# Last batch tile of the DLRM tower: uniform 64-sample pieces, a new PSUM home for the last layer-2 output, and a reordered tail on the tensor, scalar and vector engines

A Trainium2 kernel in raw Bass, reviewed for correctness before it was run.

## The reference

~~~python
import numpy as np
import jax
import jax.numpy as jnp
def _softmax(x, axis=-1):
    return jax.nn.softmax(x, axis=axis)
def _gelu(x):
    return jax.nn.gelu(x, approximate=True)
def _silu(x):
    return jax.nn.silu(x)
def _sigmoid(x):
    return jax.nn.sigmoid(x)
def _layernorm(x, axis=-1, eps=1e-05):
    m = jnp.mean(x, axis=axis, keepdims=True)
    v = jnp.var(x, axis=axis, keepdims=True)
    return (x - m) / jnp.sqrt(v + eps)
def _scatter_add(tgt, idx, src, axis=0):
    return tgt.at[idx].add(src)
def _segment_sum(src, seg, n):
    return jax.ops.segment_sum(src, seg, n)
kernel_name = 'mk_dlrm_tower_d1_rec_r8_90fccf'
def setup_inputs(seed: int=0):
    np.random.seed(seed)
    _w = jnp.asarray
    def _rec_inputs():
        import jax
        import jax.numpy as jnp
        _tk = jax.random.key(seed)
        ids = jnp.stack([jax.random.randint(jax.random.fold_in(_tk, 200 + f), (512,), 0, v, jnp.int32) for f, v in enumerate([1250, 1000, 1250, 1250, 12500, 1250, 125000, 1000, 12500, 1250, 1250, 1250, 12500, 1000, 12500, 12500, 1000, 12500, 1250, 1000, 1250, 1000, 12500, 1000, 1250, 1000])], axis=1)
        tbl_0 = 0.05 * jax.random.normal(jax.random.fold_in(_tk, 500 + 0), (1250, 128), jnp.float32)
        tbl_1 = 0.05 * jax.random.normal(jax.random.fold_in(_tk, 500 + 1), (1000, 128), jnp.float32)
        tbl_2 = 0.05 * jax.random.normal(jax.random.fold_in(_tk, 500 + 2), (1250, 128), jnp.float32)
        tbl_3 = 0.05 * jax.random.normal(jax.random.fold_in(_tk, 500 + 3), (1250, 128), jnp.float32)
        tbl_4 = 0.05 * jax.random.normal(jax.random.fold_in(_tk, 500 + 4), (12500, 128), jnp.float32)
        tbl_5 = 0.05 * jax.random.normal(jax.random.fold_in(_tk, 500 + 5), (1250, 128), jnp.float32)
        tbl_6 = 0.05 * jax.random.normal(jax.random.fold_in(_tk, 500 + 6), (125000, 128), jnp.float32)
        tbl_7 = 0.05 * jax.random.normal(jax.random.fold_in(_tk, 500 + 7), (1000, 128), jnp.float32)
        tbl_8 = 0.05 * jax.random.normal(jax.random.fold_in(_tk, 500 + 8), (12500, 128), jnp.float32)
        tbl_9 = 0.05 * jax.random.normal(jax.random.fold_in(_tk, 500 + 9), (1250, 128), jnp.float32)
        tbl_10 = 0.05 * jax.random.normal(jax.random.fold_in(_tk, 500 + 10), (1250, 128), jnp.float32)
        tbl_11 = 0.05 * jax.random.normal(jax.random.fold_in(_tk, 500 + 11), (1250, 128), jnp.float32)
        tbl_12 = 0.05 * jax.random.normal(jax.random.fold_in(_tk, 500 + 12), (12500, 128), jnp.float32)
        tbl_13 = 0.05 * jax.random.normal(jax.random.fold_in(_tk, 500 + 13), (1000, 128), jnp.float32)
        tbl_14 = 0.05 * jax.random.normal(jax.random.fold_in(_tk, 500 + 14), (12500, 128), jnp.float32)
        tbl_15 = 0.05 * jax.random.normal(jax.random.fold_in(_tk, 500 + 15), (12500, 128), jnp.float32)
        tbl_16 = 0.05 * jax.random.normal(jax.random.fold_in(_tk, 500 + 16), (1000, 128), jnp.float32)
        tbl_17 = 0.05 * jax.random.normal(jax.random.fold_in(_tk, 500 + 17), (12500, 128), jnp.float32)
        tbl_18 = 0.05 * jax.random.normal(jax.random.fold_in(_tk, 500 + 18), (1250, 128), jnp.float32)
        tbl_19 = 0.05 * jax.random.normal(jax.random.fold_in(_tk, 500 + 19), (1000, 128), jnp.float32)
        tbl_20 = 0.05 * jax.random.normal(jax.random.fold_in(_tk, 500 + 20), (1250, 128), jnp.float32)
        tbl_21 = 0.05 * jax.random.normal(jax.random.fold_in(_tk, 500 + 21), (1000, 128), jnp.float32)
        tbl_22 = 0.05 * jax.random.normal(jax.random.fold_in(_tk, 500 + 22), (12500, 128), jnp.float32)
        tbl_23 = 0.05 * jax.random.normal(jax.random.fold_in(_tk, 500 + 23), (1000, 128), jnp.float32)
        tbl_24 = 0.05 * jax.random.normal(jax.random.fold_in(_tk, 500 + 24), (1250, 128), jnp.float32)
        tbl_25 = 0.05 * jax.random.normal(jax.random.fold_in(_tk, 500 + 25), (1000, 128), jnp.float32)
        _rk = jax.random.fold_in(_tk, 7)
        r_dense_features = -0.000520686 + 1.00062 * jax.random.normal(jax.random.fold_in(_rk, 101), (512, 128), jnp.float32)
        W_top1 = 0.0405887 * jax.random.normal(jax.random.fold_in(_tk, 801), (607, 512), jnp.float32)
        W_top2 = 0.0441942 * jax.random.normal(jax.random.fold_in(_tk, 802), (512, 256), jnp.float32)
        W_top3 = 0.0625 * jax.random.normal(jax.random.fold_in(_tk, 803), (256, 1), jnp.float32)
        b_top1 = jnp.zeros((512,), jnp.float32)
        b_top2 = jnp.zeros((256,), jnp.float32)
        return (r_dense_features, ids, tbl_0, tbl_1, tbl_2, tbl_3, tbl_4, tbl_5, tbl_6, tbl_7, tbl_8, tbl_9, tbl_10, tbl_11, tbl_12, tbl_13, tbl_14, tbl_15, tbl_16, tbl_17, tbl_18, tbl_19, tbl_20, tbl_21, tbl_22, tbl_23, tbl_24, tbl_25, W_top1, b_top1, W_top2, b_top2, W_top3)
    r_dense_features, ids, tbl_0, tbl_1, tbl_2, tbl_3, tbl_4, tbl_5, tbl_6, tbl_7, tbl_8, tbl_9, tbl_10, tbl_11, tbl_12, tbl_13, tbl_14, tbl_15, tbl_16, tbl_17, tbl_18, tbl_19, tbl_20, tbl_21, tbl_22, tbl_23, tbl_24, tbl_25, W_top1, b_top1, W_top2, b_top2, W_top3 = _rec_inputs()
    def _L0_rec_setup():
        import jax, jax.numpy as jnp
        import numpy as np
        NUM_SPARSE = 26
        EMBED_DIM = 128
        BATCH = 2048
        key = jax.random.key(seed)
        k1, k2 = jax.random.split(key)
        dense_features = jax.random.normal(k1, (BATCH, EMBED_DIM), dtype=jnp.float32)
        sparse_features = jax.random.normal(k2, (BATCH, NUM_SPARSE, EMBED_DIM), dtype=jnp.float32)
        return {'dense_features': dense_features, 'sparse_features': sparse_features}
    _L0_rec_all = _L0_rec_setup()
    _L0_rec_in = {k: v for k, v in _L0_rec_all.items() if k in ()}
    del _L0_rec_all
    return {'r_dense_features': r_dense_features, 'ids': ids, 'tbl_0': tbl_0, 'tbl_1': tbl_1, 'tbl_2': tbl_2, 'tbl_3': tbl_3, 'tbl_4': tbl_4, 'tbl_5': tbl_5, 'tbl_6': tbl_6, 'tbl_7': tbl_7, 'tbl_8': tbl_8, 'tbl_9': tbl_9, 'tbl_10': tbl_10, 'tbl_11': tbl_11, 'tbl_12': tbl_12, 'tbl_13': tbl_13, 'tbl_14': tbl_14, 'tbl_15': tbl_15, 'tbl_16': tbl_16, 'tbl_17': tbl_17, 'tbl_18': tbl_18, 'tbl_19': tbl_19, 'tbl_20': tbl_20, 'tbl_21': tbl_21, 'tbl_22': tbl_22, 'tbl_23': tbl_23, 'tbl_24': tbl_24, 'tbl_25': tbl_25, 'W_top1': W_top1, 'b_top1': b_top1, 'W_top2': W_top2, 'b_top2': b_top2, 'W_top3': W_top3}
def reference(r_dense_features, ids, tbl_0, tbl_1, tbl_2, tbl_3, tbl_4, tbl_5, tbl_6, tbl_7, tbl_8, tbl_9, tbl_10, tbl_11, tbl_12, tbl_13, tbl_14, tbl_15, tbl_16, tbl_17, tbl_18, tbl_19, tbl_20, tbl_21, tbl_22, tbl_23, tbl_24, tbl_25, W_top1, b_top1, W_top2, b_top2, W_top3):
    import jax
    import jax.numpy as jnp
    def _L0_rec_ref(dense_features, sparse_features):
        import jax, jax.numpy as jnp
        import numpy as np
        NUM_SPARSE = 26
        EMBED_DIM = 128
        BATCH = 2048
        F = NUM_SPARSE + 1
        combined = jnp.concatenate([dense_features[:, None, :], sparse_features], axis=1)
        interactions = jnp.einsum('bfd,bgd->bfg', combined, combined)
        iu, ju = jnp.triu_indices(F, k=1)
        interactions_flat = interactions[:, iu, ju]
        return jnp.concatenate([dense_features, interactions_flat], axis=1)
    e = jnp.stack([tbl_0[ids[:, 0]], tbl_1[ids[:, 1]], tbl_2[ids[:, 2]], tbl_3[ids[:, 3]], tbl_4[ids[:, 4]], tbl_5[ids[:, 5]], tbl_6[ids[:, 6]], tbl_7[ids[:, 7]], tbl_8[ids[:, 8]], tbl_9[ids[:, 9]], tbl_10[ids[:, 10]], tbl_11[ids[:, 11]], tbl_12[ids[:, 12]], tbl_13[ids[:, 13]], tbl_14[ids[:, 14]], tbl_15[ids[:, 15]], tbl_16[ids[:, 16]], tbl_17[ids[:, 17]], tbl_18[ids[:, 18]], tbl_19[ids[:, 19]], tbl_20[ids[:, 20]], tbl_21[ids[:, 21]], tbl_22[ids[:, 22]], tbl_23[ids[:, 23]], tbl_24[ids[:, 24]], tbl_25[ids[:, 25]]], axis=1)
    z = _L0_rec_ref(r_dense_features, e)
    z = z.reshape(z.shape[0], -1)
    h = jnp.concatenate([z, r_dense_features], axis=1)
    h = jnp.maximum(h @ W_top1 + b_top1, 0.0)
    h = jnp.maximum(h @ W_top2 + b_top2, 0.0)
    y = h @ W_top3
    return y
_drawn_inputs = setup_inputs
def setup_inputs(seed=0):
    import zlib
    import numpy as np
    out = dict(_drawn_inputs(seed))
    spreads = {'b_top1': (0.0, 0.1), 'b_top2': (0.0, 0.1)}
    factors = {}
    for name, (base, spread) in spreads.items():
        noise = np.random.default_rng([zlib.crc32(name.encode()), seed]).standard_normal(out[name].shape)
        drawn = base * np.exp(spread * noise) if base else spread * noise
        out[name] = jnp.asarray(drawn.astype(out[name].dtype))
    for name, factor in factors.items():
        out[name] = (out[name] * factor).astype(out[name].dtype)
    return out
~~~

## The kernel before

This version passed the check below.

~~~python
from contextlib import ExitStack
import numpy as np
import concourse.bass as bass
from concourse import mybir
F32 = mybir.dt.float32
F32R = mybir.dt.float32r
I32 = mybir.dt.int32
I16 = mybir.dt.int16
ALU = mybir.AluOpType
ACT = mybir.ActivationFunctionType
TABLES = 26
FEATURES = TABLES + 1
SLOTS = 32
COLUMNS = 14
PAIR_PARTS = 4
HOT_GROUPS = ((0,), (2, 3), (1, 7), (13, 16), (19, 21), (23, 25))
GROUP_PARTS = (10, 10, 8, 8, 8, 8)
HOT = tuple(i for group in HOT_GROUPS for i in group)
HOT_PARTS = tuple(parts for group, parts in zip(HOT_GROUPS, GROUP_PARTS) for i in group)
GATHERED = tuple(i for i in range(TABLES) if i not in HOT)
PIECE_PARTS = 4
def group_cuts(g):
    if g == 0:
        return ((0, 2), (2, 4), (6, 4))
    return tuple((c, min(PIECE_PARTS, GROUP_PARTS[g] - c)) for c in range(0, GROUP_PARTS[g], PIECE_PARTS))
PIECES_HOT = [(g, t, c, count) for g in range(len(HOT_GROUPS)) for c, count in group_cuts(g) for t in range(len(HOT_GROUPS[g]))]
PARTS = [(g, c) for g in range(len(HOT_GROUPS)) for c in range(GROUP_PARTS[g])]
UNIT, BLOCK = 32, 64
TOGETHER = 4
UNITS_PER_TILE = 4
GROUPS = 3
SINGLE = len(GATHERED) - GROUPS * TOGETHER
PASSES = 1 + UNITS_PER_TILE
GATHERS = SINGLE + UNITS_PER_TILE * GROUPS
TURN_BEHIND = {(1, 4): 0, (1, 9): 1, (2, 3): 2, (2, 7): 3, (3, 3): 4, (3, 7): 5, (4, 3): 6, (4, 7): 7, (5, 3): 8, (5, 7): 9}
LOW_BEHIND = ((0, 1), (0, 3), (0, 5), (0, 7), (0, 9), (1, 0), (1, 2), (1, 4), (1, 5), (1, 7), (1, 9), (2, 0), (2, 2), (2, 5), (2, 7), (3, 0), (3, 2), (3, 5), (3, 7), (4, 0), (4, 2), (4, 5), (4, 7), (5, 0), (5, 2))
WARM = (4, 3)
FEATURE_OF = (0, *(1 + i for i in HOT), *(1 + i for i in GATHERED))
def pair_places():
    for k in range(4):
        for g in range(SLOTS):
            for i in range(PAIR_PARTS):
                c = 4 * i + k
                if g >= FEATURES or c >= COLUMNS:
                    yield 32 * k + g, i, None, False
                elif c + 1 <= g <= c + 13:
                    yield 32 * k + g, i, (c, g), False
                elif c + COLUMNS < FEATURES and g != c + COLUMNS:
                    yield 32 * k + g, i, (min(g, c + COLUMNS), max(g, c + COLUMNS)), True
                else:
                    yield 32 * k + g, i, None, False
FREE_ROWS = ((27, 5, 0, 4), (59, 5, 0, 4), (91, 5, 0, 3), (64, 64, 3, 1), (123, 5, 0, 3))
def dense_places():
    return [(p, i) for row, rows, part, parts in FREE_ROWS for i in range(part, part + parts) for p in range(row, row + rows)]
def pieces():
    whole = [(n * BLOCK, BLOCK) for n in range(7)]
    return whole + [(7 * BLOCK, UNIT), (7 * BLOCK + UNIT, UNIT)]
PIECES = pieces()
def sample_order():
    return [first + (2 * h + a) * (size // 4) + q for first, size in PIECES for q in range(size // 4) for a in range(2) for h in range(2)]
def pieces_through(sample):
    return sum(first + count <= sample for first, count in PIECES)
def pass_of(u):
    return PASSES * (u // UNITS_PER_TILE) + 1 + u % UNITS_PER_TILE
def dlrm_program(nc, ids, gathered_tables, hot_ids, hot_tables, dense_t, dense_f, w_pairs, w_dense, w2, columns, last_rows, late_rows, y):
    dim, batch = dense_f.shape
    P = 128
    tiles, units, blocks = batch // P, batch // UNIT, batch // BLOCK
    tile_blocks, quads = P // BLOCK, BLOCK // 4
    hidden1, hidden2 = w_pairs.shape[2], w2.shape[1]
    n1, n2 = hidden1 // P, hidden2 // P
    n_hot, n_groups, n_pieces = len(HOT), len(HOT_GROUPS), len(PIECES_HOT)
    piece_ring, ids_ring, rows_ring, hot_ring = 8, 3, 9, 8
    passes = tiles * PASSES
    widest = max(GROUPS, SINGLE)
    assert hidden1 == 512 and 1 + n_hot + len(GATHERED) == FEATURES
    with ExitStack() as ctx:
        def sbuf(name, shape, dt=F32):
            return ctx.enter_context(nc.sbuf_tensor(name, shape, dt))
        def psum(name, shape):
            return ctx.enter_context(nc.psum_tensor(name, shape, F32))
        def sem(name):
            return ctx.enter_context(nc.semaphore(name))
        ids_sb = sbuf("ids_sb", [P, tiles + 1, GATHERS], I32)
        row_at = sbuf("row_at", [P, tiles, GATHERS], I32)
        rows = sbuf("rows", [P, rows_ring, widest, dim])
        dense_sb = sbuf("dense_sb", [P, batch])
        features_t = sbuf("features_t", [P, batch // 2, SLOTS, 2])
        pairs = sbuf("pairs", [P, 2, 2, PAIR_PARTS, P])
        late_sb = sbuf("late_sb", [P, PAIR_PARTS], I32)
        w_pairs_sb = sbuf("w_pairs_sb", [P, PAIR_PARTS, hidden1])
        w_dense_sb = sbuf("w_dense_sb", [P, 2, hidden1])
        w2_sb = sbuf("w2_sb", [P, n1, hidden2])
        b1_sb = sbuf("b1_sb", [P, n1])
        last_rows_sb = sbuf("last_rows_sb", [P, 2, hidden2])
        hidden1_t = sbuf("hidden1_t", [P, n1, P])
        biased2 = sbuf("biased2", [P, hidden2])
        weighed2 = sbuf("weighed2", [P, 2, hidden2])
        ones = sbuf("ones", [1, P])
        y_columns = sbuf("y_columns", [P, tiles])
        y_rows = sbuf("y_rows", [tiles, P])
        ident = sbuf("ident", [P, P])
        row_ids = sbuf("row_ids", [P, 2, max(GROUP_PARTS)])
        hot_ids_sb = sbuf("hot_ids_sb", [P, ids_ring, 2, batch], I16)
        table_sb = sbuf("table_sb", [P, piece_ring, PIECE_PARTS * dim])
        table_hi = sbuf("table_hi", [P, piece_ring, PIECE_PARTS * dim], F32R)
        table_lo = sbuf("table_lo", [P, piece_ring, PIECE_PARTS * dim], F32R)
        one_hot = sbuf("one_hot", [P, hot_ring, 2, batch], F32R)
        turn_ps = psum("turn_ps", [P, 2, 512])
        gram_ps = psum("gram_ps", [P, 2, quads, 2 * SLOTS])
        layer1_ps = psum("layer1_ps", [P, 512])
        layer2_ps = psum("layer2_ps", [P, 512])
        first_ids_in, ids_in, dense_in, rows_found = sem("first_ids_in"), sem("ids_in"), sem("dense_in"), sem("rows_found")
        hot_ids_in = [sem(f"hot_ids_in{g}") for g in range(n_groups)]
        piece_in = [sem(f"piece_in{q}") for q in range(n_pieces)]
        weights_in, pair_weights_in, dense_weights_in = sem("weights_in"), sem("pair_weights_in"), sem("dense_weights_in")
        w_summed, w_joined = sem("w_summed"), sem("w_joined")
        slots_zeroed, pairs_zeroed = sem("slots_zeroed"), sem("pairs_zeroed")
        ones_made = sem("ones_made")
        ident_zeroed, ident_made, row_ids_made = sem("ident_zeroed"), sem("ident_made"), sem("row_ids_made")
        hi_made, hi_banked, lo_made, one_hot_made = sem("hi_made"), sem("hi_banked"), sem("lo_made"), sem("one_hot_made")
        part_used, hot_placed, last_placed = sem("part_used"), sem("hot_placed"), sem("last_placed")
        dense_joined = [sem(f"dense_joined{t}") for t in range(tiles)]
        rows_in = [sem(f"rows_in{p}") for p in range(passes)]
        last_rows_in = sem("last_rows_in")
        turned, placed = sem("turned"), sem("placed")
        dense_placed = sem("dense_placed")
        gram_done, pairs_act, pairs_dve, folded = sem("gram_done"), sem("pairs_act"), sem("pairs_dve"), sem("folded")
        layer1_done, layer1_out = sem("layer1_done"), sem("layer1_out")
        layer2_done, layer2_biased = sem("layer2_done"), sem("layer2_biased")
        y_out, y_turned, y_copied, y_stored = sem("y_out"), sem("y_turned"), sem("y_copied"), sem("y_stored")
        n_other_loads = 4
        n_w_runs = sum(d == 0 or dense_places()[d - 1] != (p - 1, i) for d, (p, i) in enumerate(dense_places()[:dim]))
        first_gathered = 1 + n_hot
        def samples_of(p):
            t, h = p // PASSES, p % PASSES - 1
            return (t * P, P) if h < 0 else (t * P + h * UNIT, UNIT)
        def gathers_of(p):
            return SINGLE if p % PASSES == 0 else GROUPS
        def tables_of(p):
            return SINGLE if p % PASSES == 0 else GROUPS * TOGETHER
        def pass_columns(p):
            first, size = samples_of(p)
            at = first_gathered if size == P else first_gathered + SINGLE
            return features_t[:, first // 2:(first + size) // 2, at:at + tables_of(p), :]
        def turned_pass(p):
            first, size = samples_of(p)
            return turn_ps[:, p % 2, 0:tables_of(p) * size].rearrange("p (s b two) -> p b s two", two=2, b=size // 2)
        last_turned = turn_ps[:, passes % 2, 0:UNIT * TOGETHER]
        def pair_block(n, j, k):
            count = len(range(k, COLUMNS, 4))
            first, size = PIECES[n]
            nq = size // 4
            b = first % P + nq * j
            at = FEATURES * (j % 2)
            src = gram_ps[32 * j:32 * j + FEATURES, n % 2, 0:nq, at:at + 2 * COLUMNS].rearrange("p q (h c) -> p h c q", h=2)
            return pairs[32 * k:32 * k + FEATURES, first // P % 2, :, 0:count, b:b + nq], src[:, :, k:k + 4 * (count - 1) + 1:4, :]
        def quadrants_of_act(n):
            return (0,) if n == 7 else (0, 1)
        def hot_bank(g, t):
            return gram_ps[:, g % 2, t * quads // 2:(t + 1) * quads // 2, :].rearrange("p q c -> p (q c)")
        hi_banks = [layer1_ps[:, :], layer2_ps[:, :]]
        def row_id(g, c):
            return row_ids[:, int(GROUP_PARTS[g] != GROUP_PARTS[-1]), c:c + 1]
        def tables_through(g):
            return sum(len(group) for group in HOT_GROUPS[:g + 1])
        def hot_table(g, t):
            return tables_through(g) - len(HOT_GROUPS[g]) + t
        def parts_through(g, c):
            return PARTS.index((g, c)) + 1
        def piece_uses(q):
            g, t, first, count = PIECES_HOT[q]
            return parts_through(g, first + count - 1)
        def pieces_of(g):
            return [q for q, piece in enumerate(PIECES_HOT) if piece[0] == g]
        def piece_columns(of, q, c=None):
            g, t, first, count = PIECES_HOT[q]
            span = slice(0, count * dim) if c is None else slice((c - first) * dim, (c - first + 1) * dim)
            return of[:, q % piece_ring, span]
        def piece_with(g, t, c):
            return [q for q, (pg, pt, first, count) in enumerate(PIECES_HOT) if (pg, pt) == (g, t) and first <= c < first + count][0]
        def one_hot_at(g, c):
            return one_hot[:, PARTS.index((g, c)) % hot_ring, :, :]
        layer1_at = [layer1_ps[:, m * P:(m + 1) * P] for m in range(n1)]
        layer2_at = [layer2_ps[:, h * hidden2:(h + 1) * hidden2] for h in range(2)]
        spare = gram_ps[:, 1, quads // 2:quads // 2 + 2, :].rearrange("p q c -> p (q c)")
        last_layer1_at = [layer1_ps[:, 0:P], turn_ps[:, 0, 0:P], turn_ps[:, 1, 0:P], spare]
        y_rows_at = layer1_ps[0:tiles, P:2 * P]
        def piece_in_memory(q):
            g, t, first, count = PIECES_HOT[q]
            at = (sum(HOT_PARTS[:hot_table(g, t)]) + first) * dim
            return hot_tables[:, at:at + count * dim]
        with nc.Block() as block:
            @block.sync
            def _(sp):
                def load_hot_ids(g):
                    first, size = hot_table(g, 0), len(HOT_GROUPS[g])
                    if g >= ids_ring:
                        sp.wait_ge(one_hot_made, parts_through(g - ids_ring, GROUP_PARTS[g - ids_ring] - 1))
                    sp.dma_start(hot_ids_sb[:, g % ids_ring, 0:size, :], hot_ids[:, first:first + size, :]).then_inc(hot_ids_in[g], 16)
                def load_piece(q):
                    if q >= piece_ring:
                        sp.wait_ge(lo_made, q - piece_ring + 1)
                    sp.dma_start(piece_columns(table_sb, q), piece_in_memory(q)).then_inc(piece_in[q], 16)
                sp.dma_start(ids_sb[:, 0:2, :], ids[:, 0:2, :]).then_inc(first_ids_in, 16)
                for q in pieces_of(0):
                    load_piece(q)
                for g in range(1, n_groups):
                    load_hot_ids(g)
                    for q in pieces_of(g):
                        load_piece(q)
                    if g == 1:
                        sp.dma_start(ids_sb[:, 2:, :], ids[:, 2:, :]).then_inc(ids_in, 16)
                    if g == 3:
                        sp.dma_start(w_dense_sb[:, :, :], w_dense).then_inc(dense_weights_in, 16)
                        sp.dma_start(dense_sb[:, :], dense_f).then_inc(dense_in, 16)
                        sp.dma_start(w_pairs_sb[:, :, :], w_pairs).then_inc(pair_weights_in, 16)
                sp.dma_start(w2_sb[:, :, :], w2.rearrange("(c p) n -> p c n", p=P)).then_inc(weights_in, 16)
                sp.dma_start(last_rows_sb[:, :, :], last_rows.broadcast_to([P, 2, hidden2])).then_inc(weights_in, 16)
                sp.dma_start(b1_sb[:, :], columns).then_inc(weights_in, 16)
                sp.dma_start(late_sb[:, :], late_rows).then_inc(weights_in, 16)
                def join_dense(t):
                    at = 0
                    for row, rows_, part, parts in FREE_ROWS:
                        sp.dma_start(pairs[row:row + rows_, t % 2, 0, part:part + parts, :],
                                     dense_t[at:at + rows_ * parts, t * P:(t + 1) * P].rearrange("(i r) b -> r i b", i=parts)
                                     ).then_inc(dense_joined[t], 16)
                        at += rows_ * parts
                sp.wait_ge(w_summed, 1)
                sp.wait_ge(pair_weights_in, 16)
                for d, (p, i) in enumerate(dense_places()[:dim]):
                    if d == 0 or dense_places()[d - 1] != (p - 1, i):
                        run = 1
                        while d + run < dim and dense_places()[d + run] == (p + run, i):
                            run += 1
                        sp.dma_start(w_pairs_sb[p:p + run, i, :], w_dense_sb[d:d + run, 0, :]).then_inc(w_joined, 16)
                sp.wait_ge(pairs_zeroed, 1)
                join_dense(0)
                join_dense(1)
                for t in range(tiles - 2):
                    sp.wait_ge(layer1_done, (t + 1) * n1)
                    join_dense(t + 2)
                sp.wait_ge(y_copied, 1)
                sp.dma_start(y.rearrange("(t p) o -> t (p o)", p=P), y_rows[:, :]).then_inc(y_stored, 16)
                sp.wait_ge(y_stored, 16)
            @block.gpsimd
            def _(pool):
                nc.gpsimd.memset(ident[:, :], 0.0).then_inc(ident_zeroed, 1)
                for kind, parts in enumerate((GROUP_PARTS[-1], max(GROUP_PARTS))):
                    nc.gpsimd.iota(row_ids[:, kind, 0:parts], pattern=[[1, parts]], base=0, channel_multiplier=parts,
                                   allow_small_or_imprecise_dtypes=True).then_inc(row_ids_made, 1)
                pool.wait_ge(ident_zeroed, 1)
                nc.gpsimd.affine_select(out=ident[:, :], in_=ident[:, :], compare_op=ALU.not_equal, fill=1.0,
                                        base=0, pattern=[[-1, P]], channel_multiplier=1).then_inc(ident_made, 1)
                nc.gpsimd.memset(features_t[:, batch // 4:, FEATURES:SLOTS, :], 0.0).then_inc(slots_zeroed, 1)
                nc.gpsimd.memset(pairs[:, :, 1, :, :], 0.0).then_inc(pairs_zeroed, 1)
                for t in range(tiles):
                    pool.wait_ge(rows_found, 1 + min(t, 1))
                    for h in range(PASSES):
                        p = PASSES * t + h
                        if p >= rows_ring:
                            pool.wait_ge(turned, p - rows_ring + 1)
                        for m in range(gathers_of(p)):
                            at = m if h == 0 else SINGLE + (h - 1) * GROUPS + m
                            pool.indirect_dma_start(rows[:, p % rows_ring, m, :], None, gathered_tables,
                                                    bass.IndirectOffsetOnAxis(ap=row_at[:, t, at:at + 1], axis=0)
                                                    ).then_inc(last_rows_in if t == tiles - 1 and at == GATHERS - 1
                                                               else rows_in[p], 16)
            @block.scalar
            def _(act):
                act.dma_start(hot_ids_sb[:, 0, 0:1, :], hot_ids[:, 0:1, :]).then_inc(hot_ids_in[0], 16)
                def place_pass(p):
                    act.wait_ge(turned, p + 1)
                    act.copy(pass_columns(p), turned_pass(p)).then_inc(placed, 1)
                def place_last_pass():
                    p, most = passes - 1, TOGETHER * (GROUPS - 1)
                    act.wait_ge(turned, p + 1)
                    act.copy(pass_columns(p)[:, :, 0:most, :], turned_pass(p)[:, :, 0:most, :]).then_inc(placed, 1)
                    act.wait_ge(turned, p + 2)
                    act.copy(pass_columns(p)[:, :, most:, :], last_turned.rearrange("p (s b two) -> p b s two", two=2, s=TOGETHER)).then_inc(placed, 1)
                def split(these):
                    for q in these:
                        act.wait_ge(piece_in[q], 16)
                        if q >= piece_ring:
                            act.wait_ge(part_used, piece_uses(q - piece_ring))
                        nc.scalar.activation(piece_columns(table_hi, q), piece_columns(table_sb, q), ACT.Copy).then_inc(hi_made, 1)
                    for q in these:
                        if q >= 2:
                            act.wait_ge(lo_made, q - 1)
                        act.wait_ge(hi_made, q + 1)
                        nc.scalar.activation(hi_banks[q % 2][:, 0:PIECES_HOT[q][3] * dim], piece_columns(table_hi, q).bitcast(F32),
                                             ACT.Copy).then_inc(hi_banked, 1)
                def place_hot(g):
                    act.wait_ge(part_used, parts_through(g, GROUP_PARTS[g] - 1))
                    for first, end in ((0, BLOCK), (BLOCK, batch)) if g == n_groups - 1 else ((0, batch),):
                        for t in range(1 if g == n_groups - 1 else len(HOT_GROUPS[g])):
                            act.copy(features_t[:, first // 2:end // 2, 1 + hot_table(g, t), :],
                                     hot_bank(g, t)[:, first:end].rearrange("p (b two) -> p b two", two=2)).then_inc(hot_placed, 1)
                turn_in = {place: p for place, p in TURN_BEHIND.items()}
                for q in pieces_of(0):
                    split([q])
                split(pieces_of(1)[0:2])
                split(pieces_of(1)[2:4])
                place_hot(0)
                split(pieces_of(1)[4:])
                split(pieces_of(2)[:2])
                place_pass(turn_in[1, 4])
                split(pieces_of(2)[2:])
                place_pass(turn_in[1, 9])
                split(pieces_of(3)[:2])
                for g in range(2, n_groups):
                    place_hot(g - 1)
                    if g + 1 < n_groups:
                        split(pieces_of(g + 1)[2:])
                    if (g, 3) in turn_in:
                        place_pass(turn_in[g, 3])
                    if g + 2 < n_groups:
                        split(pieces_of(g + 2)[:2])
                    if g == n_groups - 1:
                        place_hot(g)
                    place_pass(turn_in[g, 7])
                def pairs_of_act(n, quadrants=(0, 1)):
                    act.wait_ge(gram_done, n + 1)
                    for j in quadrants:
                        for k in range(4):
                            last = act.copy(*pair_block(n, j, k))
                    if j == quadrants_of_act(n)[-1]:
                        last.then_inc(pairs_act, 1)
                def layer1_relu(t, at):
                    if t >= 1:
                        act.wait_ge(layer2_done, t)
                    for m in range(n1):
                        if t < tiles - 1:
                            act.wait_ge(layer1_done, (t + 1) * n1)
                        else:
                            act.wait_ge(layer1_done, t * n1 + m + 1)
                        nc.scalar.activation(hidden1_t[:, m, :], at[m], ACT.Relu, bias=b1_sb[:, m:m + 1]).then_inc(layer1_out, 1)
                act.wait_ge(weights_in, 16 * n_other_loads)
                act.wait_ge(pairs_zeroed, 1)
                pairs_of_act(0)
                pairs_of_act(1)
                place_pass(PASSES * 2)
                place_pass(pass_of(8))
                pairs_of_act(2)
                place_pass(pass_of(9))
                pairs_of_act(3)
                layer1_relu(0, layer1_at)
                place_pass(pass_of(10))
                pairs_of_act(4)
                place_pass(pass_of(11))
                layer1_relu(1, layer1_at)
                place_pass(PASSES * 3)
                pairs_of_act(5, (0,))
                place_pass(pass_of(12))
                place_pass(pass_of(13))
                pairs_of_act(5, (1,))
                pairs_of_act(6, (0,))
                place_pass(pass_of(14))
                pairs_of_act(6, (1,))
                pairs_of_act(7, (0,))
                place_last_pass()
                layer1_relu(2, layer1_at)
                pairs_of_act(8)
                layer1_relu(tiles - 1, last_layer1_at)
                act.wait_ge(y_turned, 1)
                act.copy(y_rows[:, :], y_rows_at).then_inc(y_copied, 1)
            @block.vector
            def _(dve):
                nc.vector.memset(features_t[:, 0:batch // 4, FEATURES:SLOTS, :], 0.0).then_inc(slots_zeroed, 1)
                nc.vector.memset(ones[:, :], 1.0).then_inc(ones_made, 1)
                dve.wait_ge(first_ids_in, 16)
                nc.vector.tensor_tensor(row_at[:, 0, :], ids_sb[:, 1, :], ids_sb[:, 0, :], ALU.add).then_inc(rows_found, 1)
                dve.wait_ge(row_ids_made, 2)
                def find_other_rows():
                    dve.wait_ge(ids_in, 16)
                    starts = ids_sb[:, 0:1, :].broadcast_to([P, tiles - 1, GATHERS])
                    nc.vector.tensor_tensor(row_at[:, 1:, :], ids_sb[:, 2:, :], starts, ALU.add).then_inc(rows_found, 1)
                def low_part(q):
                    dve.wait_ge(hi_banked, q + 1)
                    if q >= piece_ring:
                        dve.wait_ge(part_used, piece_uses(q - piece_ring))
                    nc.vector.tensor_tensor(piece_columns(table_lo, q), piece_columns(table_sb, q),
                                            hi_banks[q % 2][:, 0:PIECES_HOT[q][3] * dim], ALU.subtract).then_inc(lo_made, 1)
                def one_hot_part(g, c):
                    size = len(HOT_GROUPS[g])
                    if c == 0:
                        dve.wait_ge(hot_ids_in[g], 16)
                    if parts_through(g, c) > hot_ring:
                        dve.wait_ge(part_used, parts_through(g, c) - hot_ring)
                    nc.vector.tensor_scalar(one_hot_at(g, c)[:, 0:size, :], hot_ids_sb[:, g % ids_ring, 0:size, :], row_id(g, c),
                                            None, ALU.is_equal).then_inc(one_hot_made, 1)
                def sum_dense_weights():
                    dve.wait_ge(dense_weights_in, 16)
                    nc.vector.tensor_tensor(w_dense_sb[:, 0, :], w_dense_sb[:, 0, :], w_dense_sb[:, 1, :], ALU.add).then_inc(w_summed, 1)
                for g in range(n_groups):
                    for c in range(GROUP_PARTS[g]):
                        one_hot_part(g, c)
                        if (g, c) in LOW_BEHIND:
                            low_part(LOW_BEHIND.index((g, c)))
                        if (g, c) == (1, 8):
                            find_other_rows()
                        if (g, c) == (4, 1):
                            sum_dense_weights()
                dve.wait_ge(dense_in, 16)
                nc.vector.tensor_copy(features_t[:, :, 0, :], dense_sb[:, :].rearrange("p (b two) -> p b two", two=2)).then_inc(dense_placed, 1)
                dve.wait_ge(part_used, len(PARTS))
                for first, end in ((0, BLOCK), (BLOCK, batch)):
                    nc.vector.tensor_copy(features_t[:, first // 2:end // 2, n_hot, :],
                                          hot_bank(n_groups - 1, 1)[:, first:end].rearrange("p (b two) -> p b two", two=2)).then_inc(last_placed, 1)
                def pairs_of_dve(n):
                    dve.wait_ge(gram_done, n + 1)
                    for j in [j for j in range(4) if j not in quadrants_of_act(n)]:
                        for k in range(4):
                            last = nc.vector.tensor_copy(*pair_block(n, j, k))
                    last.then_inc(pairs_dve, 1)
                def fold(n):
                    dve.wait_ge(pairs_act, n + 1)
                    dve.wait_ge(pairs_dve, n + 1)
                    first, size = PIECES[n]
                    dve.wait_ge(dense_joined[first // P], 16 * len(FREE_ROWS))
                    b = first % P
                    both = pairs[:, first // P % 2, :, :, b:b + size]
                    late = late_sb[:, :].rearrange("p (i o) -> p i o", o=1).broadcast_to([P, PAIR_PARTS, size])
                    nc.vector.copy_predicated(both[:, 0], late, both[:, 1]).then_inc(folded, 1)
                def score(t):
                    dve.wait_ge(layer2_done, t + 1)
                    biased = layer2_at[t % 2]
                    if t < tiles - 1:
                        nc.vector.tensor_tensor(biased2[:, :], layer2_at[t % 2], last_rows_sb[:, 0, :], ALU.add).then_inc(layer2_biased, 1)
                        dve.wait_ge(layer2_biased, t + 1)
                        biased = biased2[:, :]
                    nc.vector.scalar_tensor_tensor(weighed2[:, t % 2, :], biased, 0.0, last_rows_sb[:, 1, :], ALU.max, ALU.mult,
                                                   accum_out=y_columns[:, t:t + 1]).then_inc(y_out, 1)
                dve.wait_ge(weights_in, 16 * n_other_loads)
                dve.wait_ge(pairs_zeroed, 1)
                pairs_of_dve(0)
                pairs_of_dve(1)
                fold(0)
                fold(1)
                pairs_of_dve(2)
                fold(2)
                pairs_of_dve(3)
                fold(3)
                pairs_of_dve(4)
                fold(4)
                score(0)
                pairs_of_dve(5)
                fold(5)
                score(1)
                pairs_of_dve(6)
                pairs_of_dve(7)
                fold(6)
                fold(7)
                pairs_of_dve(8)
                fold(8)
                score(2)
                score(3)
            @block.tensor
            def _(pe):
                def turn_pass(p):
                    if p >= 2:
                        pe.wait_ge(placed, p - 1)
                    pe.wait_ge(rows_in[p], 16 * gathers_of(p))
                    for m in range(gathers_of(p)):
                        last = nc.tensor.transpose(turn_ps[:, p % 2, m * P:(m + 1) * P], rows[:, p % rows_ring, m, :], ident[:, :])
                    last.then_inc(turned, 1)
                def turn_last_pass():
                    p = passes - 1
                    pe.wait_ge(placed, p - 1)
                    pe.wait_ge(rows_in[p], 16 * (GROUPS - 1))
                    for m in range(GROUPS - 1):
                        last = nc.tensor.transpose(turn_ps[:, p % 2, m * P:(m + 1) * P], rows[:, p % rows_ring, m, :], ident[:, :])
                    last.then_inc(turned, 1)
                    pe.wait_ge(placed, p)
                    pe.wait_ge(last_rows_in, 16)
                    nc.tensor.transpose(last_turned, rows[:, p % rows_ring, GROUPS - 1, :], ident[:, :]).then_inc(turned, 1)
                def products(n):
                    first, size = PIECES[n]
                    if n < 2:
                        pe.wait_ge(slots_zeroed, 2)
                        pe.wait_ge(dense_placed, 1)
                        pe.wait_ge(hot_placed, n_hot - 1 + n)
                        pe.wait_ge(last_placed, 1 + n)
                    pe.wait_ge(placed, pass_of((first + size) // UNIT - 1) + 1 + (first + size == batch))
                    if n >= 2:
                        pe.wait_ge(pairs_act, n - 1)
                        pe.wait_ge(pairs_dve, n - 1)
                    for q in range(size // 4):
                        for h in range(2):
                            two = first // 2 + 2 * q
                            last = nc.tensor.matmul(gram_ps[64 * h:64 * h + SLOTS + FEATURES, n % 2, q, 0:2 * FEATURES],
                                                    features_t[:, two:two + 2, :, h].rearrange("p a s -> p (a s)")[:, 0:SLOTS + FEATURES],
                                                    features_t[:, two:two + 2, 0:FEATURES, h], start=True, stop=True)
                    last.then_inc(gram_done, 1)
                def layer1_pairs(t, m, at):
                    pe.wait_ge(folded, pieces_through((t + 1) * P))
                    for i in range(PAIR_PARTS):
                        last = nc.tensor.matmul(at[m], w_pairs_sb[:, i, m * P:(m + 1) * P], pairs[:, t % 2, 0, i, :],
                                                start=(i == 0), stop=(i == PAIR_PARTS - 1))
                    last.then_inc(layer1_done, 1)
                def layer1(t, parts):
                    if t >= 1:
                        pe.wait_ge(layer1_out, t * n1)
                    for m in parts:
                        layer1_pairs(t, m, layer1_at)
                def layer2(t):
                    if t >= 1:
                        pe.wait_ge(layer2_biased, t)
                    for i in range(n1):
                        if t == tiles - 1:
                            pe.wait_ge(layer1_out, t * n1 + i + 1)
                        elif i == 0:
                            pe.wait_ge(layer1_out, (t + 1) * n1)
                        last = nc.tensor.matmul(layer2_at[t % 2], hidden1_t[:, i, :], w2_sb[:, i, :],
                                                start=(i == 0 and t < tiles - 1), stop=(i == n1 - 1))
                    last.then_inc(layer2_done, 1)
                def last_bias():
                    pe.wait_ge(layer2_biased, tiles - 1)
                    pe.wait_ge(weights_in, 16 * n_other_loads)
                    pe.wait_ge(ones_made, 1)
                    nc.tensor.matmul(layer2_at[(tiles - 1) % 2], ones[:, :], last_rows_sb[0:1, 0, :], start=True, stop=False)
                pe.wait_ge(ident_made, 1)
                for copies in WARM:
                    idents = ident[:, :].rearrange("p (o c) -> p o c", o=1).broadcast_to([P, copies, P])
                    nc.tensor.matmul(turn_ps[:, 1, 0:copies * P], ident[:, :], idents, start=True, stop=True)
                for g, c in PARTS:
                    if c == 0 and g >= 2:
                        pe.wait_ge(hot_placed, tables_through(g - 2))
                    pe.wait_ge(one_hot_made, parts_through(g, c))
                    for t in range(len(HOT_GROUPS[g])):
                        q = piece_with(g, t, c)
                        if c == PIECES_HOT[q][2]:
                            pe.wait_ge(hi_made, q + 1)
                            pe.wait_ge(lo_made, q + 1)
                        nc.tensor.matmul(hot_bank(g, t), piece_columns(table_hi, q, c), one_hot_at(g, c)[:, t, :],
                                         start=(c == 0), stop=False)
                        last = nc.tensor.matmul(hot_bank(g, t), piece_columns(table_lo, q, c), one_hot_at(g, c)[:, t, :],
                                                start=False, stop=(c == GROUP_PARTS[g] - 1))
                    last.then_inc(part_used, 1)
                    if (g, c) in TURN_BEHIND:
                        turn_pass(TURN_BEHIND[g, c])
                products(0)
                products(1)
                turn_pass(PASSES * 2)
                turn_pass(pass_of(8))
                products(2)
                turn_pass(pass_of(9))
                products(3)
                pe.wait_ge(w_joined, 16 * n_w_runs)
                layer1(0, (0, 1, 2, 3))
                turn_pass(pass_of(10))
                products(4)
                layer2(0)
                turn_pass(pass_of(11))
                layer1(1, (0, 1, 2, 3))
                turn_pass(PASSES * 3)
                products(5)
                turn_pass(pass_of(12))
                turn_pass(pass_of(13))
                layer2(1)
                products(6)
                turn_pass(pass_of(14))
                layer1(2, (0,))
                products(7)
                layer1(2, (1, 2))
                turn_last_pass()
                layer1(2, (3,))
                products(8)
                layer2(2)
                for m in range(n1):
                    layer1_pairs(tiles - 1, m, last_layer1_at)
                last_bias()
                layer2(tiles - 1)
                pe.wait_ge(y_out, tiles)
                nc.tensor.transpose(y_rows_at, y_columns[:, :], ident[:, :]).then_inc(y_turned, 1)
def kernel(**inputs):
    import numpy as _np
    import concourse.bacc as _bacc
    from concourse import mybir as _mybir
    from concourse.bass_utils import run_bass_kernel_spmd as _run
    nc = _bacc.Bacc("TRN2", target_bir_lowering=False, num_devices=1)
    arrays = {}
    def give(name, a):
        a = _np.ascontiguousarray(a)
        arrays[f"in_{name}"] = a
        return nc.dram_tensor(f"in_{name}", a.shape, _mybir.dt.from_np(a.dtype), kind="ExternalInput").ap()
    w1 = _np.asarray(inputs["W_top1"])
    dim = inputs["r_dense_features"].shape[1]
    pair_row = {}
    for a in range(FEATURES):
        for b in range(a + 1, FEATURES):
            pair_row[a, b] = dim + len(pair_row)
    w_pairs = _np.zeros((128, PAIR_PARTS, w1.shape[1]), w1.dtype)
    late_rows = _np.zeros((128, PAIR_PARTS), _np.int32)
    for p, i, pair, late in pair_places():
        late_rows[p, i] = late
        if pair is not None:
            w_pairs[p, i] = w1[pair_row[tuple(sorted(FEATURE_OF[s] for s in pair))]]
    w_dense = _np.stack([w1[:dim], w1[dim + len(pair_row):]], axis=1)
    dense = _np.asarray(inputs["r_dense_features"])
    dense_t = _np.zeros((len(dense_places()), dense.shape[0]), dense.dtype)
    dense_t[:dim] = dense.T
    order = sample_order()
    columns = _np.asarray(inputs["b_top1"]).reshape(-1, 128).T
    last_rows = _np.stack([_np.asarray(inputs[n]).reshape(-1) for n in ("b_top2", "W_top3")])[None]
    tables = [_np.asarray(inputs[f"tbl_{i}"]) for i in range(TABLES)]
    ids = _np.asarray(inputs["ids"])[order]
    single = ids[:, list(GATHERED[:SINGLE])].reshape(-1, 128, SINGLE).transpose(1, 0, 2)
    by_unit = ids[:, list(GATHERED[SINGLE:])].reshape(-1, UNITS_PER_TILE, UNIT, GROUPS, TOGETHER)
    by_unit = by_unit.transpose(4, 2, 0, 1, 3).reshape(128, -1, UNITS_PER_TILE * GROUPS)
    starts = _np.cumsum([0] + [tables[i].shape[0] for i in GATHERED])[:-1].astype(_np.int32)
    single_starts = _np.tile(starts[None, :SINGLE], (128, 1))
    unit_starts = _np.tile(_np.repeat(starts[SINGLE:].reshape(GROUPS, TOGETHER).T, UNIT, axis=0), UNITS_PER_TILE)
    table_starts = _np.concatenate([single_starts, unit_starts], axis=1).astype(_np.int32)
    low_halves = _np.ascontiguousarray(ids.T[list(HOT)]).view(_np.int16)[:, ::2]
    hot_tables = []
    for i, parts in zip(HOT, HOT_PARTS):
        padded = _np.zeros((128 * parts, dim), w1.dtype)
        padded[:tables[i].shape[0]] = tables[i]
        hot_tables.append(padded.reshape(128, parts * dim))
    args = [
        give("ids", _np.concatenate([table_starts[:, None], _np.concatenate([single, by_unit], axis=2)], axis=1)),
        give("gathered_tables", _np.concatenate([tables[i] for i in GATHERED])),
        give("hot_ids", _np.broadcast_to(low_halves, (128, *low_halves.shape))),
        give("hot_tables", _np.concatenate(hot_tables, axis=1)),
        give("dense_t", dense_t),
        give("dense_f", dense[order].T),
        give("w_pairs", w_pairs),
        give("w_dense", w_dense),
        give("w2", inputs["W_top2"]),
        give("columns", columns),
        give("last_rows", last_rows),
        give("late_rows", late_rows),
    ]
    y = nc.dram_tensor("y", (inputs["ids"].shape[0], 1), _mybir.dt.float32, kind="ExternalOutput").ap()
    dlrm_program(nc, *args, y)
    r = _run(nc, [arrays], core_ids=[0])
    return r.results[0]["y"]
~~~

## The change

The change drops the two 32-sample pieces at the end of the batch, so that all 512 samples are processed as eight 64-sample pieces with one split of the quadrants between ScalarE and VectorE. The last tile's layer-2 accumulation moves out of `layer2_ps` into the half of `gram_ps` that piece 6 leaves free. Its bias matmul can then run before the last layer 1, and PE no longer waits for the third tile's score. The spare layer-1 block moves to the same half of `gram_ps`, and the final turns, products and folds are reordered to suit.

~~~diff
--- before.py
+++ after.py
@@ -51,12 +51,9 @@
                     yield 32 * k + g, i, None, False
 FREE_ROWS = ((27, 5, 0, 4), (59, 5, 0, 4), (91, 5, 0, 3), (64, 64, 3, 1), (123, 5, 0, 3))
 def dense_places():
     return [(p, i) for row, rows, part, parts in FREE_ROWS for i in range(part, part + parts) for p in range(row, row + rows)]
-def pieces():
-    whole = [(n * BLOCK, BLOCK) for n in range(7)]
-    return whole + [(7 * BLOCK, UNIT), (7 * BLOCK + UNIT, UNIT)]
-PIECES = pieces()
+PIECES = [(n * BLOCK, BLOCK) for n in range(8)]
 def sample_order():
     return [first + (2 * h + a) * (size // 4) + q for first, size in PIECES for q in range(size // 4) for a in range(2) for h in range(2)]
 def pieces_through(sample):
     return sum(first + count <= sample for first, count in PIECES)
@@ -155,9 +152,9 @@
             at = FEATURES * (j % 2)
             src = gram_ps[32 * j:32 * j + FEATURES, n % 2, 0:nq, at:at + 2 * COLUMNS].rearrange("p q (h c) -> p h c q", h=2)
             return pairs[32 * k:32 * k + FEATURES, first // P % 2, :, 0:count, b:b + nq], src[:, :, k:k + 4 * (count - 1) + 1:4, :]
         def quadrants_of_act(n):
-            return (0,) if n == 7 else (0, 1)
+            return (0, 1)
         def hot_bank(g, t):
             return gram_ps[:, g % 2, t * quads // 2:(t + 1) * quads // 2, :].rearrange("p q c -> p (q c)")
         hi_banks = [layer1_ps[:, :], layer2_ps[:, :]]
         def row_id(g, c):
@@ -181,10 +178,11 @@
             return [q for q, (pg, pt, first, count) in enumerate(PIECES_HOT) if (pg, pt) == (g, t) and first <= c < first + count][0]
         def one_hot_at(g, c):
             return one_hot[:, PARTS.index((g, c)) % hot_ring, :, :]
         layer1_at = [layer1_ps[:, m * P:(m + 1) * P] for m in range(n1)]
-        layer2_at = [layer2_ps[:, h * hidden2:(h + 1) * hidden2] for h in range(2)]
-        spare = gram_ps[:, 1, quads // 2:quads // 2 + 2, :].rearrange("p q c -> p (q c)")
+        last_layer2_at = gram_ps[:, 0, 0:hidden2 // (2 * SLOTS), :].rearrange("p q c -> p (q c)")
+        layer2_at = [layer2_ps[:, t % 2 * hidden2:(t % 2 + 1) * hidden2] for t in range(tiles - 1)] + [last_layer2_at]
+        spare = gram_ps[:, 0, quads // 2:quads // 2 + 2, :].rearrange("p q c -> p (q c)")
         last_layer1_at = [layer1_ps[:, 0:P], turn_ps[:, 0, 0:P], turn_ps[:, 1, 0:P], spare]
         y_rows_at = layer1_ps[0:tiles, P:2 * P]
         def piece_in_memory(q):
             g, t, first, count = PIECES_HOT[q]
@@ -356,12 +354,11 @@
                 pairs_of_act(5, (1,))
                 pairs_of_act(6, (0,))
                 place_pass(pass_of(14))
                 pairs_of_act(6, (1,))
-                pairs_of_act(7, (0,))
                 place_last_pass()
                 layer1_relu(2, layer1_at)
-                pairs_of_act(8)
+                pairs_of_act(7)
                 layer1_relu(tiles - 1, last_layer1_at)
                 act.wait_ge(y_turned, 1)
                 act.copy(y_rows[:, :], y_rows_at).then_inc(y_copied, 1)
             @block.vector
@@ -423,11 +420,11 @@
                     late = late_sb[:, :].rearrange("p (i o) -> p i o", o=1).broadcast_to([P, PAIR_PARTS, size])
                     nc.vector.copy_predicated(both[:, 0], late, both[:, 1]).then_inc(folded, 1)
                 def score(t):
                     dve.wait_ge(layer2_done, t + 1)
-                    biased = layer2_at[t % 2]
+                    biased = layer2_at[t]
                     if t < tiles - 1:
-                        nc.vector.tensor_tensor(biased2[:, :], layer2_at[t % 2], last_rows_sb[:, 0, :], ALU.add).then_inc(layer2_biased, 1)
+                        nc.vector.tensor_tensor(biased2[:, :], layer2_at[t], last_rows_sb[:, 0, :], ALU.add).then_inc(layer2_biased, 1)
                         dve.wait_ge(layer2_biased, t + 1)
                         biased = biased2[:, :]
                     nc.vector.scalar_tensor_tensor(weighed2[:, t % 2, :], biased, 0.0, last_rows_sb[:, 1, :], ALU.max, ALU.mult,
                                                    accum_out=y_columns[:, t:t + 1]).then_inc(y_out, 1)
@@ -447,13 +444,11 @@
                 pairs_of_dve(5)
                 fold(5)
                 score(1)
                 pairs_of_dve(6)
+                fold(6)
                 pairs_of_dve(7)
-                fold(6)
                 fold(7)
-                pairs_of_dve(8)
-                fold(8)
                 score(2)
                 score(3)
             @block.tensor
             def _(pe):
@@ -503,23 +498,24 @@
                         pe.wait_ge(layer1_out, t * n1)
                     for m in parts:
                         layer1_pairs(t, m, layer1_at)
                 def layer2(t):
-                    if t >= 1:
+                    if 1 <= t < tiles - 1:
                         pe.wait_ge(layer2_biased, t)
                     for i in range(n1):
                         if t == tiles - 1:
                             pe.wait_ge(layer1_out, t * n1 + i + 1)
                         elif i == 0:
                             pe.wait_ge(layer1_out, (t + 1) * n1)
-                        last = nc.tensor.matmul(layer2_at[t % 2], hidden1_t[:, i, :], w2_sb[:, i, :],
+                        last = nc.tensor.matmul(layer2_at[t], hidden1_t[:, i, :], w2_sb[:, i, :],
                                                 start=(i == 0 and t < tiles - 1), stop=(i == n1 - 1))
                     last.then_inc(layer2_done, 1)
                 def last_bias():
-                    pe.wait_ge(layer2_biased, tiles - 1)
+                    pe.wait_ge(pairs_act, len(PIECES) - 1)
+                    pe.wait_ge(pairs_dve, len(PIECES) - 1)
                     pe.wait_ge(weights_in, 16 * n_other_loads)
                     pe.wait_ge(ones_made, 1)
-                    nc.tensor.matmul(layer2_at[(tiles - 1) % 2], ones[:, :], last_rows_sb[0:1, 0, :], start=True, stop=False)
+                    nc.tensor.matmul(last_layer2_at, ones[:, :], last_rows_sb[0:1, 0, :], start=True, stop=False)
                 pe.wait_ge(ident_made, 1)
                 for copies in WARM:
                     idents = ident[:, :].rearrange("p (o c) -> p o c", o=1).broadcast_to([P, copies, P])
                     nc.tensor.matmul(turn_ps[:, 1, 0:copies * P], ident[:, :], idents, start=True, stop=True)
@@ -559,18 +555,16 @@
                 turn_pass(pass_of(13))
                 layer2(1)
                 products(6)
                 turn_pass(pass_of(14))
-                layer1(2, (0,))
+                layer1(2, (0, 1))
+                turn_last_pass()
+                layer1(2, (2, 3))
                 products(7)
-                layer1(2, (1, 2))
-                turn_last_pass()
-                layer1(2, (3,))
-                products(8)
                 layer2(2)
+                last_bias()
                 for m in range(n1):
                     layer1_pairs(tiles - 1, m, last_layer1_at)
-                last_bias()
                 layer2(tiles - 1)
                 pe.wait_ge(y_out, tiles)
                 nc.tensor.transpose(y_rows_at, y_columns[:, :], ident[:, :]).then_inc(y_turned, 1)
 def kernel(**inputs):
~~~

## The check

The check is the build for the chip, then a run in the instruction-level simulator with its race detector on. The run must end, and the outputs must be finite and agree with the reference within bounds. The ways it can end:

A. it passes
B. a data race: two accesses to the same memory (SBUF, PSUM or DRAM) that nothing orders, a PSUM bank conflict among them
C. a semaphore race: a wait that different increments can meet, or an increment or clear that is not ordered with a wait and can change what the wait sees
D. deadlock or hang: instructions wait on each other for ever, whether the build finds the cycle, the simulator stops, or the run times out
E. NaN or inf turns up in an output or on the way
F. wrong values: finite, but they differ from the reference by more than the check allows
G. a read of memory that was never written or still holds another tile's data, or an access out of bounds
H. the build refuses the kernel: no space, an operand or instruction that the hardware rules do not allow, or a check of the builder such as low-precision accumulation
I. the chip stops the program with an error

## The review, before the run

Sizes: `batch` is 512, `tiles` is 4, `passes` is 20 and `PIECES` has 8 entries. `gram_ps` holds 2 × 16 × 64 fp32 per partition, which is four banks: index 0 quads 0-7 (G0a), quads 8-15 (G0b), and the same for index 1 (G1a, G1b).

**Reuse of gram index 0.** This is the riskiest part. `last_layer2_at` is `gram_ps[:, 0, 0:4, :]`, 256 columns of G0a. `spare` is quads 8-9 of index 0, 128 columns of G0b. The last user of index 0 is piece 6; piece 7 writes index 1. `last_bias` waits `pairs_act` and `pairs_dve` at `len(PIECES) - 1` = 7, so both engines have finished reading piece 6. The `spare` write comes later on PE and also follows `folded` ≥ 8. ScalarE and VectorE may still read piece 7 while the bias is written, but from G1a and G1b.

**Accumulation bits.** `last_bias` opens G0a with `start=True`, and every matmul of `layer2(3)` uses `start=False`. The groups between them write `layer1_ps`, `turn_ps` 0, `turn_ps` 1 and G0b. None is in G0a, so no start clears its bits. By the Trainium skill's PSUM page a start clears only the bank that it writes.

**Dropped wait.** `layer2(3)` no longer waits `layer2_biased`. `score(2)` reads `layer2_ps`, while tile 3 now writes G0a. `layer2(1)` and `layer2(2)` still wait for 1 and 2. ScalarE reading `spare` in G0b does not meet PE writing G0a.

**Other last layer-1 targets.** `layer2(2)` waits `layer1_out` ≥ 12, so `layer1_ps` has been read by then. `products(7)` waits `placed` ≥ pass_of(15)+1+1 = 21, so both turn banks have been read. The final transpose into `layer1_ps` follows `y_out` ≥ 4 and the `layer1_out` ≥ 16 wait.

**Counts.**
- `placed`: passes 0-18 give 19 and the last pass gives 2, total 21.
- `turned`: total 21, matching `p + 2` for p = 19.
- `gram_done`, `pairs_act`, `pairs_dve` and `folded`: 8 each. The split calls for pieces 5 and 6 increment `pairs_act` only at quadrant 1.
- `pieces_through` gives 2, 4, 6, 8 for the four tiles.

**Deadlock.** PE runs products(6), turn 18, layer1(2,(0,1)), the last turn, layer1(2,(2,3)), products(7). ScalarE runs pairs 6 around place 18, then the last place, relu 2, pairs 7. The last turn needs `placed` 18 and 19, both issued by ScalarE before it waits for that turn. Relu 2 needs `layer1_done` 12 and `layer2_done` 2, both earlier on PE. `layer2(2)` then needs only relu 2 and `score(1)`. VectorE's `fold(6)` needs `pairs_act` 7, which ScalarE reaches before the last place; `fold(7)` needs pairs 7, already behind relu 2. `dense_joined[3]` needs only `layer1_done` ≥ 8. No cycle.

**The `pairs` buffer.** `fold(6)` touches columns 0-63 of half 1, and piece 7 writes 64-127, so the new order cannot overlap. Earlier readers of half 1, `layer1(1)` and `fold(3)`, precede `products(7)` through PE order and `folded` ≥ 4.

**Layout.** `sample_order`, `pair_block` and `products` all derive from `PIECES`. Piece 7 gives `nq` = 16 and `b` = 64 + 16j, ending at 128. `products(7)` waits for both of its units. Quadrants 0-1 go to ScalarE and 2-3 to VectorE, so concurrent reads of G1 stay in different quadrants.

**Shapes and numerics.** The `layer2_at` slices have the right precedence and four entries. The 256-column output fits one bank. The sum still starts from the bias, as before.

The place deserving least trust is the open G0a group held across the four layer-1 groups; the bank arithmetic closes it.

Chances: A 94%, B 2%, C 0.5%, D 1%, E 0.3%, F 1%, G 0.4%, H 0.7%, I 0.1%.

Forecast: A

## The result

The version passed the check.

## An earlier try

An earlier version of this change failed with a data race:

~~~text
PsumBankConflict: PSUM bank conflict (core 0): Activation READ(gram_ps) and the earlier DVE READ(gram_ps) both use PSUM bank 4, partitions 32-63, and nothing orders them: the earlier instruction is DVE instruction #156 and engine Activation is only synchronized with DVE instructions through #141. Two engines may not access one 2048-byte PSUM bank within the same 32-partition quadrant at the same time, reads included and whether or not their bytes overlap (here partitions 32-58 on DVE and 32-58 on Activation): the bank is one single-ported RAM per partition and the hardware does not arbitrate. On trn2 the NEFF runs to completion and NRT reports TRAINIUM_NC_ERROR_TYPE_PSUM_COLLISION (NRT_EXEC_COMPLETED_WITH_ERR, code 1004), a colliding read can return corrupted data and a colliding Activation or DVE write is mostly dropped; measured for every pairing of a PE write, an Activation read or write and a DVE read or write in one block, clean across quadrants and across banks. Order the two with a semaphore wait, or put them on different banks. (neuron-cc's scheduler fences such pairs, in a pass concourse does not run; Tile serializes the accesses to each PSUM bank.)
[cut]
~~~

From that version to this one:

~~~diff
--- before.py
+++ after.py
@@ -153,7 +153,7 @@
             src = gram_ps[32 * j:32 * j + FEATURES, n % 2, 0:nq, at:at + 2 * COLUMNS].rearrange("p q (h c) -> p h c q", h=2)
             return pairs[32 * k:32 * k + FEATURES, first // P % 2, :, 0:count, b:b + nq], src[:, :, k:k + 4 * (count - 1) + 1:4, :]
         def quadrants_of_act(n):
-            return (0,) if n == 7 else (0, 1)
+            return (0, 1)
         def hot_bank(g, t):
             return gram_ps[:, g % 2, t * quads // 2:(t + 1) * quads // 2, :].rearrange("p q c -> p (q c)")
         hi_banks = [layer1_ps[:, :], layer2_ps[:, :]]
~~~

## Which parts matter

Each of these was run through the same check:

- the change without its part at lines 55 to 58 (from `def pieces():`) of the kernel before: deadlocked ("DeadlockException: Deadlock detected! / simulate(): machine quiescent with 46 timeline(s) still parked — deadlock: /   core 0 I-151: parked on SemWait { wait: SyncWait { sync_type: semaphore, id: 191, ant_name: Some("y_copied"), wait_mode: sem_ge_imm, wait_value: Some(1), wait_reg: None }, receive_overhead_ns: 0 }")
- the change without its part at lines 360 to 429 (from `pairs_of_act(7, (0,))`) of the kernel before: was refused by the build ("IndexError: list index out of range /   line 267, in dlrm_program: @block.scalar /   line 361, in _: pairs_of_act(8)")
- the change without its part at lines 518 to 572 (from `pe.wait_ge(layer2_biased, tiles - 1)`) of the kernel before: was refused by the build ("IndexError: list index out of range /   line 631, in kernel: dlrm_program(nc, *args, y) /   line 453, in dlrm_program: @block.tensor")

## Why

The check passed. The review's account stands on the code, and the earlier try confirms one part of it directly.

**Who reads which quadrant.** VectorE takes `[j for j in range(4) if j not in quadrants_of_act(n)]`. ScalarE takes its own argument, and `pairs_of_act(7)` uses the default `quadrants=(0, 1)`. The two sets are disjoint only if `quadrants_of_act(7)` contains both 0 and 1.

In the earlier try it still returned `(0,)` for 7. VectorE then read quadrants 1 to 3 and ScalarE read 0 and 1, so both read partitions 32-58 of the same bank. The tool names exactly these: "partitions 32-63 … (here partitions 32-58 on DVE and 32-58 on Activation)". The single line `return (0, 1)` separates that version from this one, so this run decides the point.

A second fault lay behind it, counted from the code and not reported by the tool. After the call `j` is 1, and `if j == quadrants_of_act(n)[-1]` would compare it with 0. `pairs_act` would stop at 7, and `fold(7)` waits for 8.

**Number of pieces.** `PIECES` has eight entries, and the engine programs issue pieces 0 to 7. With the old nine-entry list the run deadlocked. In code order, PE passes `products(7)`, `layer2(2)` and `last_bias()`, then reaches `layer1_pairs(3, 0)`, which waits `folded` ≥ `pieces_through(512)` = 9. VectorE's last fold is `fold(7)`, followed by `score(2)` and `score(3)`, so `folded` ends at 8. PE therefore waits for ever, `y_turned` never comes, ScalarE never copies, and SP stays parked on `y_copied`, as printed. The PE end of this chain is counted from the code.

The other two removals stop with "list index out of range". One names `pairs_of_act(8)`. The other names only the tensor block, where the restored `products(8)` fits. They show that a call past the end of the list is refused, and nothing about ordering.

**Bias into gram index 0.** `last_bias` writes `gram_ps[:, 0, 0:4, :]`, last used by piece 6. `pe.wait_ge(pairs_act, len(PIECES) - 1)` and its `pairs_dve` twin wait for 7, the end of piece 6's reads. The VectorE wait is not redundant: the only VectorE count that `layer2(2)` before it waits for is `layer2_biased` ≥ 2, from `score(1)`, which precedes `pairs_of_dve(6)`. A count of 6 would leave that read unordered with the write (not run). Placing the output in index 1 with the same wait would meet piece 7's reads (not run).

**Open accumulation group.** The bias matmul starts the bank, and `start=(i == 0 and t < tiles - 1)` keeps `layer2(3)` from starting it again. The four layer-1 groups between write `layer1_ps`, both `turn_ps` banks and quads 8-9 of index 0, none in that bank. On a chip, putting `spare` into quads 4-5 instead would clear the bits, and the bias would be overwritten (not run).

**Dropped wait.** `layer2(3)` skips `layer2_biased`, because `score(2)` reads `layer2_ps` and the output is elsewhere. Keeping the old output place with the wait gone would set PE's write against VectorE's read in one bank (not run).

What the evidence does not settle: no run isolates the index-0 reuse or the dropped wait. They rest on the pass with the race detector on and on the counts above.

## On a chip

No chip run is shown, and neither is any gain in time. The Trainium skill's PSUM page says the chip reports no error when one group's start clears another's written-bits, so the open group across the last layer 1 would show a mistake there only through a comparison of the outputs.

## The review in hindsight

The forecast was right. The deciding steps were matching the wait of 7 to piece 6's reads, placing the layer-1 groups in other banks than the open one, and counting `folded`, `placed` and `pairs_act` to their totals.

One dependence went unstated. The review closed the quadrant split in one sentence, "Quadrants 0-1 go to ScalarE and 2-3 to VectorE", and named the open group as the place of least trust. The split is where the earlier try failed. It comes from two places that must agree: the default argument of `pairs_of_act` and `quadrants_of_act(n)`, from which VectorE takes the complement and the increment test takes its last entry. The sentence is true of this version, but it does not show that dependence, and the review did not say what one stale special case for `n == 7` would do to the reads and to `pairs_act`.

## What to carry to other kernels

When a list of work pieces is renumbered, look for every special case keyed on an index, and check that both engines derive their share from the same source. The earlier try failed on one stale index, which made two engines read one PSUM bank and quadrant; reads against reads count as a conflict. Then compare each total wait with the number of increments actually issued, since a list one entry too long turned a wait for 8 into a wait for 9 and hung the run.
